# Transposing the quantised down-weight pieces by DMA into an SBUF buffer instead of on TensorE through a PSUM bank

A Trainium2 kernel in raw Bass, reviewed for correctness before it was run.

## The reference

~~~python
import numpy as np
import jax
import jax.numpy as jnp
def _softmax(x, axis=-1):
    return jax.nn.softmax(x, axis=axis)
def _gelu(x):
    return jax.nn.gelu(x, approximate=True)
def _silu(x):
    return jax.nn.silu(x)
def _sigmoid(x):
    return jax.nn.sigmoid(x)
def _layernorm(x, axis=-1, eps=1e-05):
    m = jnp.mean(x, axis=axis, keepdims=True)
    v = jnp.var(x, axis=axis, keepdims=True)
    return (x - m) / jnp.sqrt(v + eps)
def _scatter_add(tgt, idx, src, axis=0):
    return tgt.at[idx].add(src)
def _segment_sum(src, seg, n):
    return jax.ops.segment_sum(src, seg, n)
kernel_name = 'mk_cond_seq_d2_seqx_r2_607cf9'
def setup_inputs(seed: int=0):
    np.random.seed(seed)
    _w = jnp.asarray
    def _rec_inputs():
        import jax
        import jax.numpy as jnp
        _rk = jax.random.key(seed)
        x = -0.0003929 + 0.9999 * jax.random.normal(jax.random.fold_in(_rk, 1), (4, 1024, 512), jnp.float32)
        _lenS = 1024 - jax.random.randint(jax.random.fold_in(_rk, 7), (4,), 0, max(1, 1024 // 4) + 1, jnp.int32)
        _lenS2 = 1024 - jax.random.randint(jax.random.fold_in(_rk, 8), (4,), 0, max(1, 1024 // 4) + 1, jnp.int32)
        cond_256 = -0.0209273 + 1.04763 * jax.random.normal(jax.random.fold_in(_rk, 11), (4, 128), jnp.float32)
        return (x, cond_256)
    x, cond_256 = _rec_inputs()
    def _L0_cond_setup():
        import jax, jax.numpy as jnp
        import numpy as np
        EPS = 1e-06
        def act_quant(x):
            scale = 127.0 / jnp.clip(jnp.max(jnp.abs(x), axis=-1, keepdims=True), 1e-05, None)
            return jnp.clip(jnp.round(x * scale), -128.0, 127.0) / scale
        def weight_quant(w):
            scale = 1.0 / jnp.clip(jnp.mean(jnp.abs(w)), 1e-05, None)
            return jnp.clip(jnp.round(w * scale), -1.0, 1.0) / scale
        key = jax.random.key(seed)
        k0, k1, k2, k3, k4 = jax.random.split(key, 5)
        B, S, D, FF, C = (4, 2048, 512, 2048, 128)
        return {'x': jax.random.normal(k0, (B, S, D), jnp.float32), 'cond': jax.random.normal(k1, (B, C), jnp.float32), 'norm_w': jax.random.normal(k2, (D, C), jnp.float32) * 0.02, 'up_w': jax.random.normal(k3, (2 * FF, D), jnp.float32) * 0.02, 'down_w': jax.random.normal(k4, (D, FF), jnp.float32) * 0.02}
    _L0_cond_all = _L0_cond_setup()
    _L0_cond_in = {k: v for k, v in _L0_cond_all.items() if k in ('norm_w', 'up_w', 'down_w')}
    del _L0_cond_all
    def _L1_cond_setup():
        import jax, jax.numpy as jnp
        import numpy as np
        DIM = 512
        BN = 128
        H = 128
        DELTA_SCALE = 0.1
        key = jax.random.key(seed)
        ks = jax.random.split(key, 10)
        B, L = (16, 1024)
        def init(k, shape, fan_in):
            bound = 1.0 / np.sqrt(fan_in)
            return jax.random.uniform(k, shape, jnp.float32, -bound, bound)
        return {'x': jax.random.normal(ks[0], (B, L, DIM), jnp.float32), 'h_lang': jax.random.normal(ks[1], (B, H), jnp.float32), 'Wd': init(ks[2], (BN, DIM), DIM), 'bd': init(ks[3], (BN,), DIM), 'Wu': init(ks[4], (DIM, BN), BN), 'bu': init(ks[5], (DIM,), BN), 'Wdd': init(ks[6], (BN * DIM, H), H), 'bdd': init(ks[7], (BN * DIM,), H), 'Wdu': init(ks[8], (DIM * BN, H), H), 'bdu': init(ks[9], (DIM * BN,), H)}
    _L1_cond_all = _L1_cond_setup()
    _L1_cond_in = {k: v for k, v in _L1_cond_all.items() if k in ('Wd', 'bd', 'Wu', 'bu', 'Wdd', 'bdd', 'Wdu', 'bdu')}
    del _L1_cond_all
    return {'x': x, 'cond_256': cond_256, 'L0_cond_norm_w': _L0_cond_in['norm_w'], 'L0_cond_up_w': _L0_cond_in['up_w'], 'L0_cond_down_w': _L0_cond_in['down_w'], 'L1_cond_Wd': _L1_cond_in['Wd'], 'L1_cond_bd': _L1_cond_in['bd'], 'L1_cond_Wu': _L1_cond_in['Wu'], 'L1_cond_bu': _L1_cond_in['bu'], 'L1_cond_Wdd': _L1_cond_in['Wdd'], 'L1_cond_bdd': _L1_cond_in['bdd'], 'L1_cond_Wdu': _L1_cond_in['Wdu'], 'L1_cond_bdu': _L1_cond_in['bdu']}
def reference(x, cond_256, L0_cond_norm_w, L0_cond_up_w, L0_cond_down_w, L1_cond_Wd, L1_cond_bd, L1_cond_Wu, L1_cond_bu, L1_cond_Wdd, L1_cond_bdd, L1_cond_Wdu, L1_cond_bdu):
    import jax
    import jax.numpy as jnp
    def _L0_cond_ref(x, cond, norm_w, up_w, down_w):
        import jax, jax.numpy as jnp
        import numpy as np
        EPS = 1e-06
        def act_quant(x):
            scale = 127.0 / jnp.clip(jnp.max(jnp.abs(x), axis=-1, keepdims=True), 1e-05, None)
            return jnp.clip(jnp.round(x * scale), -128.0, 127.0) / scale
        def weight_quant(w):
            scale = 1.0 / jnp.clip(jnp.mean(jnp.abs(w)), 1e-05, None)
            return jnp.clip(jnp.round(w * scale), -1.0, 1.0) / scale
        scale = cond @ norm_w.T + 1.0
        ms = jnp.mean(x * x, axis=-1, keepdims=True)
        h = x * (scale[:, None, :] * jax.lax.rsqrt(ms + EPS))
        u = h @ up_w.T
        val, gate = jnp.split(u, 2, axis=-1)
        h = val * jax.nn.gelu(gate, approximate=False)
        hq = h + jax.lax.stop_gradient(act_quant(h) - h)
        wq = down_w + jax.lax.stop_gradient(weight_quant(down_w) - down_w)
        y = hq @ wq.T
        return y + x
    def _L1_cond_ref(x, h_lang, Wd, bd, Wu, bu, Wdd, bdd, Wdu, bdu):
        import jax, jax.numpy as jnp
        import numpy as np
        DIM = 512
        BN = 128
        H = 128
        DELTA_SCALE = 0.1
        B, L, D = x.shape
        dWd = ((h_lang @ Wdd.T + bdd) * DELTA_SCALE).reshape(B, BN, D)
        dWu = ((h_lang @ Wdu.T + bdu) * DELTA_SCALE).reshape(B, D, BN)
        Wd_b = Wd + dWd
        Wu_b = Wu + dWu
        down = jax.nn.relu(jnp.einsum('bld,bnd->bln', x, Wd_b) + bd)
        up = jnp.einsum('bln,bdn->bld', down, Wu_b) + bu
        return x + up
    x = _L0_cond_ref(x, cond_256, L0_cond_norm_w, L0_cond_up_w, L0_cond_down_w)
    x = _L1_cond_ref(x, cond_256, L1_cond_Wd, L1_cond_bd, L1_cond_Wu, L1_cond_bu, L1_cond_Wdd, L1_cond_bdd, L1_cond_Wdu, L1_cond_bdu)
    return x
_drawn_inputs = setup_inputs
def setup_inputs(seed=0):
    import zlib
    import numpy as np
    out = dict(_drawn_inputs(seed))
    spreads = {}
    factors = {'L1_cond_bd': 5.009}
    for name, (base, spread) in spreads.items():
        noise = np.random.default_rng([zlib.crc32(name.encode()), seed]).standard_normal(out[name].shape)
        drawn = base * np.exp(spread * noise) if base else spread * noise
        out[name] = jnp.asarray(drawn.astype(out[name].dtype))
    for name, factor in factors.items():
        out[name] = (out[name] * factor).astype(out[name].dtype)
    return out
~~~

## The kernel before

This version passed the check below.

Parts that the change does not touch are left out, as marked.

~~~python
from contextlib import ExitStack
import concourse.bass as bass
from concourse import mybir
F32 = mybir.dt.float32
F16 = mybir.dt.float16
BF16 = mybir.dt.bfloat16
F8 = mybir.dt.float8e4
I32 = mybir.dt.int32
ALU = mybir.AluOpType
ACT = mybir.ActivationFunctionType
AX = mybir.AxisListType
P = 128
ROUND = 1.5 * 2.0 ** 23
DELTA_SCALE = 0.1
EPS = 1e-6
X_BITS = 9
W_BITS = 14
def conditioned_block(nc, x, cond, norm_w, up_w, down_w, Wd, bd, Wu, bu, Wdd, bdd, Wdu, bdu, out):
    NB, L, D = x.shape
    C = cond.shape[1]
    FF = down_w.shape[1]
    BN = Wd.shape[0]
    N = NB * L
    CH = 512
    NCH = N // CH
    TT = CH // P
    KD = D // P
    FT = FF // P
    HB = C // 32
    GROUPS = 16
    UNITS, NAT, NATT = 128, 3, 5
    assert C == P and BN == P and D == CH and L == 2 * CH and NB == 4 and FT == 16 and TT == 4 and KD == 4
    xt = x.rearrange("b l d -> (b l) d")
    ot = out.rearrange("b l d -> (b l) d")
    x1_dram = nc.dram_tensor("x1_scratch", (N, D), F32, kind="Internal").ap()
    delta_dram = nc.dram_tensor("delta_scratch", (GROUPS, P, 512), F32, kind="Internal").ap()
    delta_of = delta_dram.rearrange("g (t q b) (y k m) -> y b (g t) k q m", t=4, q=8, b=NB, y=2, k=2)
    def rows(ap, c):
        return ap[bass.ds(c * CH, CH), :].rearrange("(t p) d -> p t d", p=P)
    with ExitStack() as ctx:
        def sb(name, shape, dt):
            return ctx.enter_context(nc.sbuf_tensor(name, shape, dt))
        def sem(name):
            return ctx.enter_context(nc.semaphore(name))
        w_hi_reg = sb("w_hi", [P, KD * FF], F32)
        w_lo_reg = sb("w_lo", [P, KD * FF], F32)
        w_hi = w_hi_reg[:, :].bitcast(F16).rearrange("p (k f) -> p k f", k=KD)
        w_lo = w_lo_reg[:, :].bitcast(F16).rearrange("p (k f) -> p k f", k=KD)
        wqT = sb("wqT", [P, FT, D], F8)
        base_wd = sb("base_wd", [P, KD * BN], F32)
        base_wu = sb("base_wu", [P, D], F32)
        h = sb("h", [P, FT, CH], F32)
        qreg = sb("qreg", [P, FT * CH // 2], F32)
        q = qreg[:, :].bitcast(BF16).rearrange("p (f t) -> p f t", f=FT)
        x_split = sb("x_split", [P, 2, KD * CH], F32)
        x_halves = x_split[:, :, :].bitcast(F16).rearrange("p a (v k t) -> p a v k t", v=2, k=KD)
        xh = x_halves[:, :, 0]
        xl = x_halves[:, :, 1]
        xn = sb("xn", [P, TT, D], F32)
        xn_lo = xn[:, :, :].bitcast(F16)[:, :, 0:D]
        xn_hi = sb("xn_hi", [P, TT, D], F16)
        sc_row = sb("sc_row", [P, D], F32)
        xr = sb("xr", [P, 2, D], F32)
        g = sb("g", [P, 2, CH], F32)
        absrun = sb("absrun", [P, CH], F32)
        s_bc = sb("s_bc", [P, CH], F32)
        delta_reg = sb("delta_reg", [P, NAT + NATT, 1024], F32)
        nat = delta_reg[:, 0:NAT, :].rearrange("p s (k e) -> p s k e", k=2)
        natT = delta_reg[:, NAT:, :].rearrange("p s (k a m) -> p s k a m", k=2, a=HB)
        stage = sb("stage", [P, 512], F32)
        bu_bc = sb("bu_bc", [P, D], F32)
        identf = sb("identf", [P, P], F32)
        identb = sb("identb", [P, P], BF16)
        ones = sb("ones", [P, P], F32)
        cond_rows = sb("cond_rows", [NB, C], F32)
# ... lines 76 to 104 left out
        bank = [ctx.enter_context(nc.psum_tensor(f"bank{i}", [P, 512], F32)) for i in range(8)]
        GATE, VAL = [bank[0], bank[1]], [bank[2], bank[3]]
        Y, HY, TA, TB = bank[4:8]
# ... lines 108 to 110 left out
        def piece(p):
            o = 3072 + (p % 2) * 512
            return qreg[:, o:o + 512]
        def piece_q(p):
            return s_bc[:, :].bitcast(BF16)[:, (p % 2) * 512:(p % 2 + 1) * 512]
        def down_rows(dt):
# ... lines 117 to 121 left out
        def x_bank(k):
            return (GATE[0], TA, VAL[0], HY)[k]
        x1_buf = [xn, x_split[:, 0, :].rearrange("p (t d) -> p t d", t=TT)]
        x1T = w_hi_reg[:, 0:2 * KD * CH].rearrange("p (a k t) -> p a k t", a=2, k=KD)
        out_buf = w_hi_reg[:, 2 * KD * CH:].rearrange("p (a t d) -> p a t d", a=2, t=TT)
        down_T = w_lo_reg[:, 0:2 * CH].rearrange("p (a t) -> p a t", a=2)
        delta_d = delta_reg[:, 0:2, :].rearrange("p s e -> p (s e)").rearrange("p (b d) -> p b d", b=NB)
        delta_u = delta_reg[:, 2:4, :].rearrange("p s e -> p (s e)").rearrange("p (k b n) -> p k b n", k=KD, b=NB)
        wd_all = delta_reg[:, 4:6, :].rearrange("p s e -> p (s e)").rearrange("p (b c) -> p b c", b=NB)
        wu_all = delta_reg[:, 6:8, :].rearrange("p s e -> p (s e)").rearrange("p (b d) -> p b d", b=NB)
        x1_bank = [GATE[0], VAL[0], GATE[1], VAL[1]]
        up_bank = [HY, TB, Y, TB]
        down_bank = [TA, HY] + [TA] * (NCH - 2)
        cond_rep = xr[0:NB, 0, :]
        ident_ready, consts_ready = sem("ident_ready"), sem("consts_ready")
        small_in, base_in, cond_in = sem("small_in"), sem("base_in"), sem("cond_in")
        setup_pe, setup_act, setup_dve = (sem(n) for n in ("setup_pe", "setup_act", "setup_dve"))
        max_turned, max_found, max_spread = sem("max_turned"), sem("max_found"), sem("max_spread")
        desc_done, cond_spread, cond_turned, cond_copied, cond_ready, sc_copied = (sem(n) for n in ("desc_done", "cond_spread", "cond_turned", "cond_copied", "cond_ready", "sc_copied"))
        nat_in = [sem(f"nat_in{t}") for t in range(NAT)]
        upn_in = [sem(f"upn_in{i}") for i in range(3)]
        w_squared, w_expd, w_scaled, w_turned = sem("w_squared"), sem("w_expd"), sem("w_scaled"), sem("w_turned")
        w_hi_done, w_lo_done = sem("w_hi_done"), sem("w_lo_done")
        rows_in = [sem(f"rows_in{i}") for i in range(4)]
        rows_summed = sem("rows_summed")
        piece_in = [sem(f"piece_in{i}") for i in range(2)]
        piece_biased, piece_quant, mean_step, base_done = (sem(n) for n in (
            "piece_biased", "piece_quant", "mean_step", "base_done"))
        x0_in = [sem(f"x0_in{t}") for t in range(TT)]
        x_in, x_squared, ms_done, x_rstd, x_scaled = sem("x_in"), sem("x_squared"), sem("ms_done"), sem("x_rstd"), sem("x_scaled")
        ta_full, ta_freed, x_hi_done, x_lo_done, x_turned = (sem(n) for n in (
            "ta_full", "ta_freed", "x_hi_done", "x_lo_done", "x_turned"))
        gate_full, val_full, gelu_done, h_done, abs_done, max_done = (sem(n) for n in (
            "gate_full", "val_full", "gelu_done", "h_done", "abs_done", "max_done"))
        absrun_turned, max_read, scale_step, s_turned, s_bc_done = (sem(n) for n in (
            "absrun_turned", "max_read", "scale_step", "s_turned", "s_bc_done"))
        h_scaled, q_done = sem("h_scaled"), sem("q_done")
        nat_turned, delta_mm, stage_full, stage_free = (sem(n) for n in (
            "nat_turned", "delta_mm", "stage_full", "stage_free"))
        delta_back, delta_turned, layers_ready = (sem(n) for n in ("delta_back", "delta_turned", "layers_ready"))
        xr_in = [sem(f"xr_in{i}") for i in range(2)]
        xr_last = [sem(f"xr_last{t}") for t in range(TT)]
        x1_out = [sem(f"x1_out{i}") for i in range(2)]
        y_full, y_done = sem("y_full"), sem("y_done")
        bu_in, bd_in = sem("bu_in"), sem("bd_in")
        x1_in = [sem(f"x1_in{i}") for i in range(2)]
        x1_turned, x1T_done = sem("x1_turned"), sem("x1T_done")
        round_added, q_done_act = sem("round_added"), sem("q_done_act")
        x1_biased, down_full, relu_done, up_full, up_done = (sem(n) for n in (
            "x1_biased", "down_full", "relu_done", "up_full", "up_done"))
        out_done = [sem(f"out_done{i}") for i in range(2)]
        TA_BASE = KD
        TA_SC = TA_BASE + 2
        TA_MEAN = TA_SC + 1
        TA_PIECE = TA_MEAN + 1
        TA0 = TA_PIECE + FT // 2
        def squares_in(c, j):
            return [t for t, a in enumerate((0, 0, 1, 1) if is_first(c) else (2, 3, 4, 5)) if a == j]
        def scalings_in(c, j):
            return [t for t, a in enumerate((5, 5, 6, 6) if is_first(c) else (8, 9, 10, 11)) if a == j]
        def lower_in(c, j):
            return [t for t, a in enumerate((6, 6, 7, 7) if is_first(c) else (9, 10, 11, 12)) if a == j]
        def turns_in(c, j):
            return [t for t, a in enumerate((7, 7, 8, 8) if is_first(c) else (10, 11, 12, 13)) if a == j]
        def row_in(c, j):
            return c + 1 < NCH and ((is_first(c) and j == 4) or (c % 2 == 1 and j == 2))
        def ta_row(b):
            return TA0 + b - 1 if b else TA_SC
        def mean_slot(c):
            return 1 if is_first(c) else 5
        def is_first(c):
            return c == 0
        def is_last(c):
            return c == NCH - 1
        def x_rows(c, t):
            return g[:, t - 2, :] if is_last(c) and t >= 2 else xr[:, t % 2, :]
        block = ctx.enter_context(nc.Block())
        def units_at(c, j):
# ... lines 200 to 212 left out
        def _(sp):
            def load_x(c):
                if c == 1:
                    sp.wait_ge(ta_full, KD)
                else:
                    sp.wait_ge(x_turned, 32 * TT * (c - 1))
                sp.dma_start(xn[:, :, :], rows(xt, c)).then_inc(x_in, 16)
            def turn_x(n, t):
                cols = slice(t * P, (t + 1) * P)
                sp.wait_ge(x_hi_done, KD + TT * (n - 1) + t + 1)
                sp.dma_start(xh[:, n % 2, :, cols], xn_hi[:, t, :], transpose=True).then_inc(x_turned, 16)
                sp.wait_ge(x_lo_done, TT * (n - 1) + t + 1)
                sp.dma_start(xl[:, n % 2, :, cols], xn_lo[:, t, :], transpose=True).then_inc(x_turned, 16)
            def load_up(jj):
                if jj >= 3:
                    sp.wait_ge(w_turned, 2 * (jj - 2))
                for i in range(2):
                    r = (jj + FT * i) * P
                    sp.dma_start(upn(jj, i), up_w[r:r + P, :]).then_inc(upn_in[jj % 3], 16)
            def load_rows(dt):
                if dt == 3:
                    sp.wait_ge(rows_summed, 4)
                sp.dma_start(down_rows(dt), down_w[dt * P:(dt + 1) * P, :]).then_inc(rows_in[dt], 16)
            def load_pieces(i):
                for p in (2 * i, 2 * i + 1):
                    if i == 0 and p == 0:
                        sp.wait_ge(ta_full, TA_BASE + 2)
                    if i > 0:
                        sp.wait_ge(piece_quant, 4 * (i - 1) + 3 + p % 2)
                    dt, fb = p // 4, p % 4
                    sp.dma_start(piece(p), down_w[dt * P:(dt + 1) * P, fb * 512:(fb + 1) * 512]).then_inc(piece_in[p % 2], 16)
            def load_nat(u):
                m, t = u // 4, u % 4
                src = (Wdd, Wdu)[m % 2].rearrange("(a u p e) h -> u p a (e h)", a=2, p=P, e=4)[4 * (m // 2) + t]
                if u >= NAT:
                    sp.wait_ge(nat_turned, u - NAT + 1)
                sp.dma_start(nat[:, u % NAT, :, :], src).then_inc(nat_in[u % NAT], 16)
            def store_stage(m):
                sp.wait_ge(stage_full, m // 2 + 2)
                sp.dma_start(delta_dram[m // 2, :, :], stage[:, :]).then_inc(stage_free, 16)
            def load_deltas():
                sp.wait_ge(stage_free, 16 * (GROUPS + 1))
                sp.wait_ge(nat_turned, UNITS)
                for b in range(NB):
                    for k in range(2):
                        sp.dma_start(delta_d[64 * k:64 * k + 64, b, :], delta_of[0, b, :, k, 0:4, :]).then_inc(delta_back, 16)
                    for k in range(KD):
                        part = delta_of[1, b, 32 * (k % 2):32 * (k % 2) + 32, k // 2, 0:4, :]
                        sp.dma_start(delta_u[:, k, b, :], part).then_inc(delta_back, 16)
            def load_xr(c, t):
                if t >= 2:
                    sp.wait_ge(x1_out[t % 2], 16 * (2 * c + 1))
                sp.dma_start(xr[:, t % 2, :], xt[bass.ds(c * CH + t * P, P), :]).then_inc(xr_in[t % 2], 16)
            def load_last_xr(t):
# ... lines 267 to 283 left out
            def run(c, par, b):
                first, last = is_first(c), b is None
                for j in range(FT):
                    if first and j < FT - 4:
                        load_up(j + 4)
                    if not last and not first and j == 1:
                        load_x(c + 1)
                    if not last:
                        for t in turns_in(c, j):
                            turn_x(c + 1, t)
                    if last and j == 4:
                        sp.wait_ge(x_turned, 32 * TT * c)
                        load_x1(0, 0)
                        sp.wait_ge(val_full, FT * c)
                        load_x1(1, 1)
                    if first and j == 4:
                        load_rows(3)
                        load_pieces(0)
                    if first and 7 <= j < 14:
                        load_pieces(j - 6)
                    if first and j == 11:
                        for u in range(NAT):
                            load_nat(u)
                    for u in units_at(c, j):
                        if u + NAT < UNITS:
                            load_nat(u + NAT)
                    if not first:
                        if j in (7, 8):
                            load_xr(c - 1, j - 7)
                        if 10 <= j < 10 + TT:
                            store_x1(c - 1, j - 10)
                        if j in (11, 12):
                            load_xr(c - 1, j - 9)
                    for m in batch_at(c, j):
                        if m % 2 == 1:
                            store_stage(m)
                    if last and j == 6:
                        load_deltas()
            sp.dma_start(cond_rows[:, :], cond).then_inc(cond_in, 16)
            sp.dma_start(g[:, 0, :].rearrange("p (k c) -> p k c", k=KD),
                         norm_w.rearrange("(k p) c -> p k c", p=P)).then_inc(small_in, 16)
            for t in range(TT):
                sp.dma_start(xn[:, t, :], xt[t * P:(t + 1) * P, :]).then_inc(x0_in[t], 16)
            load_up(0)
            load_up(1)
            load_up(2)
            load_rows(0)
            sp.dma_start(base[0], Wd).then_inc(base_in, 16)
            sp.wait_ge(cond_turned, 1)
# ... lines 333 to 367 left out
        def _(pool):
            pool.memset(identf[:, :], 0.0).then_inc(ident_ready, 1)
            pool.memset(identb[:, :], 0.0).then_inc(ident_ready, 1)
            pool.wait_ge(ident_ready, 2)
            for m in (identf, identb):
                pool.affine_select(out=m[:, :], in_=m[:, :], compare_op=ALU.not_equal, fill=1.0, base=0,
                                   pattern=[[-1, P]], channel_multiplier=1).then_inc(ident_ready, 1)
# ... lines 375 to 398 left out
        def _(act):
# ... lines 400 to 406 left out
            def x_hi_first(k):
                if k == 0:
                    act.wait_ge(sc_copied, 1)
                act.wait_ge(ta_full, k + 1)
                act.activation(xh[:, 0, k, :], x_bank(k)[:, :], ACT.Copy, scale=sc_now[:, k:k + 1]).then_inc(x_hi_done, 1)
            def x_high(n, t):
                act.wait_ge(x_scaled, TT * n + t + 1)
                if t == 0 and n > 1:
                    act.wait_ge(x_turned, 32 * TT * (n - 1))
                act.activation(xn_hi[:, t, :], xn[:, t, :], ACT.Copy).then_inc(x_hi_done, 1)
            def copy_row(b):
                act.wait_ge(ta_full, ta_row(b) + 1)
                if b > 0:
                    act.wait_ge(x_scaled, TT * 2 * b)
                act.activation(sc_row[:, :], TA[:, :], ACT.Copy).then_inc(ta_freed, 1)
            def w_square(jj):
                act.wait_ge(upn_in[jj % 3], 32 * (jj // 3 + 1))
                for i in range(2):
                    m = 2 * jj + i
                    if m > 0:
                        act.wait_ge(w_squared, m)
                    act.activation(xr[:, 1, :], upn(jj, i), ACT.Square, accum_out=wss[:, m:m + 1]).then_inc(w_squared, 1)
            def w_hi_half(jj):
                for i in range(2):
                    m, ft = 2 * jj + i, jj + FT * i
                    act.wait_ge(w_turned, m + 1)
                    act.activation(w_hi[:, :, ft * P:(ft + 1) * P],
                                   w_bank(jj)[i][:, :].rearrange("p (k f) -> p k f", k=KD), ACT.Copy).then_inc(w_hi_done, 1)
            def copy_pieces(i):
                dt, f0 = i // 2, 8 * (i % 2)
                act.wait_ge(ta_full, TA_PIECE + i + 1)
                act.activation(wqT[:, f0:f0 + 8, dt * P:(dt + 1) * P],
                               TA[:, :].bitcast(BF16).rearrange("p (f d) -> p f d", f=8), ACT.Copy, saturate=False).then_inc(ta_freed, 1)
            def round_pair(c, k0):
                for k in (k0, k0 + 1):
                    act.wait_ge(h_scaled, FT * c + k + 1)
                    act.activation(h[:, k, :], h[:, k, :], ACT.Copy, bias=ROUND).then_inc(round_added, 1)
                for k in (k0, k0 + 1):
                    act.wait_ge(round_added, FT * c + k + 1)
                    act.activation(q[:, k, :], h[:, k, :], ACT.Copy, bias=-ROUND).then_inc(q_done, 1)
            def copy_scales(c):
                act.wait_ge(s_turned, c + 1)
                act.activation(s_bc[:, :], TB[:, :], ACT.Copy).then_inc(s_bc_done, 1)
            def read_sums(m):
                act.wait_ge(delta_mm, m + 2)
                act.wait_ge(stage_free, 16 * (m // 2 + 1))
                act.activation(stage[:, :], HY[:, :], ACT.Copy).then_inc(stage_full, 1)
            def run(c, par, b):
                first, last = is_first(c), b is None
                for j in range(FT):
                    n = FT * c + j
                    act.wait_ge(gate_full, n + 1)
                    if first:
                        act.wait_ge(desc_done, max(1, j - 1))
                    if not (first and j < 2):
# ... lines 462 to 481 left out
                    if first and 7 <= j < 15:
                        for p in (2 * (j - 7), 2 * (j - 7) + 1):
                            act.wait_ge(piece_in[p % 2], 16 * (p // 2 + 1))
                            if p == 0:
                                act.wait_ge(mean_step, 3)
                            act.activation(piece(p), piece(p), ACT.Copy, scale=wtot[:, 2:3], bias=ROUND).then_inc(piece_biased, 1)
                    if first and j >= 8:
                        copy_pieces(j - 8)
# ... lines 490 to 499 left out
            act.wait_ge(setup_pe, 1)
            act.activation(g[:, 1, :], GATE[0][:, :], ACT.Copy).then_inc(setup_act, 1)
            for t in range(TT - 2):
                square_x(0, 0, t)
# ... lines 504 to 511 left out
            def copy_x1(c, par, slices=range(KD)):
                if not (c < 2) and 0 in slices:
                    act.wait_ge(down_full, c - 1)
                for k in slices:
                    act.wait_ge(x1_turned, KD * c + k + 1)
                    act.activation(x1T[:, par, k, :], x1_bank[k][:, :], ACT.Copy).then_inc(x1T_done, 1)
            def relu_down(c, par):
                act.wait_ge(down_full, c + 1)
# ... lines 520 to 522 left out
            def round_tiles(m0, m1):
                for m in range(m0, m1):
                    k = 2 * m + 1
                    act.wait_ge(h_scaled, FT * (NCH - 1) + k + 1)
                    act.activation(h[:, k, :], h[:, k, :], ACT.Copy, bias=ROUND).then_inc(round_added, 1)
                    act.wait_ge(round_added, FT * (NCH - 1) + m + 1)
                    act.activation(q[:, k, :], h[:, k, :], ACT.Copy, bias=-ROUND).then_inc(q_done_act, 1)
            act.wait_ge(bd_in, 16)
            copy_x1(0, 0)
# ... lines 532 to 545 left out
        def _(dve):
# ... lines 547 to 576 left out
            def x_lo_first(k):
# ... lines 578 to 580 left out
                dve.scalar_tensor_tensor(xl[:, 0, k, :], x_bank(k)[:, :], sc_now[:, k:k + 1], xh[:, 0, k, :],
                                         ALU.mult, ALU.subtract).then_inc(ta_freed, 1)
            def scale_x(n, t, b):
                if t == 0:
                    dve.wait_ge(x_rstd, n + 1)
                    dve.wait_ge(ta_freed, ta_row(b) + 1)
                dve.scalar_tensor_tensor(xn[:, t, :], xn[:, t, :], rstd[:, t:t + 1], sc_row[:, :],
                                         ALU.mult, ALU.mult).then_inc(x_scaled, 1)
            def x_lower(n, t):
                dve.wait_ge(x_hi_done, KD + TT * (n - 1) + t + 1)
                dve.tensor_tensor(xn_lo[:, t, :], xn[:, t, :], xn_hi[:, t, :], ALU.subtract).then_inc(x_lo_done, 1)
            def finish_max(c):
                dve.wait_ge(absrun_turned, c + 1)
                dve.tensor_reduce(m4[:, :], TB[:, :].rearrange("p (t f) -> p t f", t=TT), AX.X, ALU.max).then_inc(max_read, 1)
                dve.wait_ge(max_read, c + 1)
                dve.tensor_scalar(mc[:, :], m4[:, :], 1e-5, None, ALU.max).then_inc(scale_step, 1)
                dve.wait_ge(scale_step, 4 * c + 1)
                dve.reciprocal(rs[:, :], mc[:, :]).then_inc(scale_step, 1)
                dve.wait_ge(scale_step, 4 * c + 2)
                dve.tensor_scalar(s4[:, :], rs[:, :], 127.0, None, ALU.mult).then_inc(scale_step, 1)
                dve.tensor_scalar(fy[:, :], mc[:, :], wtot[:, 3:4], None, ALU.mult).then_inc(scale_step, 1)
            def quantise(c, k0):
                if k0 == 0:
                    dve.wait_ge(s_bc_done, c + 1)
                for k in (k0, k0 + 1):
                    dve.tensor_tensor(h[:, k, :], h[:, k, :], s_bc[:, :], ALU.mult).then_inc(h_scaled, 1)
            def quant_pieces(i):
                for p in (2 * i, 2 * i + 1):
                    dve.wait_ge(piece_biased, p + 1)
                    dve.tensor_scalar(piece(p), piece(p), ROUND + 1.0, ROUND - 1.0, ALU.min, ALU.max).then_inc(piece_quant, 1)
                if i > 0:
                    dve.wait_ge(ta_full, TA_PIECE + i)
                for p in (2 * i, 2 * i + 1):
                    dve.wait_ge(piece_quant, 4 * i + 1 + p % 2)
                    dve.tensor_scalar(piece_q(p), piece(p), ROUND, None, ALU.subtract).then_inc(piece_quant, 1)
            def turn_nat(u):
                t = u % NATT
                dve.wait_ge(nat_in[u % NAT], 16 * (u // NAT + 1))
                if u >= NATT:
                    dve.wait_ge(delta_mm, (u - NATT) // 4 + 2)
                for kk in range(2):
                    last = dve.transpose(natT[:, t, kk, :, :].rearrange("p a (r e) -> p e a r", e=4), nat[:, u % NAT, kk, :])
                last.then_inc(nat_turned, 1)
            def absolute_max(c, j):
                n = FT * c + j
                dve.wait_ge(abs_done, n + 1)
                if j == 0:
                    dve.tensor_copy(absrun[:, :], g[:, 0, :]).then_inc(max_done, 1)
                else:
                    dve.wait_ge(max_done, n)
                    dve.tensor_tensor(absrun[:, :], absrun[:, :], g[:, j % 2, :], ALU.max).then_inc(max_done, 1)
            def layer_of_batch(b):
                dve.wait_ge(delta_turned, 2 * b + 1)
                dve.scalar_tensor_tensor(wd_all[:, b, :], HY[:, :], DELTA_SCALE, base_wd[:, :],
# ... lines 635 to 651 left out
            def run(c, par, b):
                first, last = is_first(c), b is None
                for j in range(FT):
# ... lines 655 to 670 left out
                    if first and j == 2:
                        dve.wait_ge(ta_full, TA_BASE + 1)
                        dve.tensor_copy(base_wd[:, :], TA[:, :]).then_inc(ta_freed, 1)
                    if first and j == 3:
                        dve.wait_ge(ta_full, TA_BASE + 2)
                        dve.tensor_copy(base_wu[:, :], TA[:, :]).then_inc(ta_freed, 1)
                    if first and j == 7:
                        dve.wait_ge(ta_full, TA_MEAN + 1)
                        dve.tensor_scalar(wtot[:, 1:2], TA[:, 0:1], 1.0 / (D * FF), 1e-5, ALU.mult,
                                          ALU.max).then_inc(ta_freed, 1)
                        dve.wait_ge(ta_freed, TA_MEAN + 1)
                        dve.reciprocal(wtot[:, 2:3], wtot[:, 1:2]).then_inc(mean_step, 1)
                        dve.tensor_scalar(wtot[:, 3:4], wtot[:, 1:2], 1.0 / 127.0, None, ALU.mult).then_inc(mean_step, 1)
# ... lines 684 to 792 left out
            for c in range(2, NCH):
                add_up(c, c % 2)
        @block.tensor
        def _(pe):
            def turn_w(jj):
                for i in range(2):
                    m = 2 * jj + i
                    pe.wait_ge(w_scaled, m + 1)
                    if jj == 1:
                        pe.wait_ge(setup_dve, 4)
                    if jj == 2:
                        pe.wait_ge(w_lo_done, i + 1)
                    if jj > 2:
                        pe.wait_ge(w_lo_done, m - 1)
                    for k in range(KD):
                        mm = pe.transpose(w_bank(jj)[i][:, k * P:(k + 1) * P], upn(jj, i)[:, k * P:(k + 1) * P], identf[:, :])
                    mm.then_inc(w_turned, 1)
            def spread_row(b):
                pe.wait_ge(ta_freed, ta_row(b))
                for k in range(KD):
                    mm = pe.transpose(TA[:, k * P:(k + 1) * P], sc[:, k, b:b + 1].to_broadcast([P, P]), identf[:, :])
                mm.then_inc(ta_full, 1)
            def turn_pieces(i):
                pe.wait_ge(piece_quant, 4 * i + 4)
                pe.wait_ge(ta_freed, TA_PIECE + i)
                for p in (2 * i, 2 * i + 1):
                    for a in range(4):
                        o = (4 * (p % 2) + a) * P
                        mm = pe.transpose(TA[:, :].bitcast(BF16)[:, o:o + P], piece_q(p)[:, a * P:(a + 1) * P], identb[:, :])
                mm.then_inc(ta_full, 1)
            def up_products(par, ft, bank, done, x_waits=False):
                cols = slice(ft * P, (ft + 1) * P)
                for k in range(KD):
                    if x_waits:
                        pe.wait_ge(ta_freed, k + 1)
                    pe.matmul(bank[:, :], w_hi[:, k, cols], xh[:, par, k, :], start=(k == 0), stop=False)
                    pe.matmul(bank[:, :], w_hi[:, k, cols], xl[:, par, k, :], start=False, stop=False)
                    mm = pe.matmul(bank[:, :], w_lo[:, k, cols], xh[:, par, k, :], start=False, stop=(k == KD - 1))
                mm.then_inc(done, 1)
            def delta_products(m):
                pe.wait_ge(nat_turned, 4 * m + 4)
                if m % 2 == 0:
                    pe.wait_ge(stage_full, m // 2 + 1)
                cols = slice(256 * (m % 2), 256 * (m % 2) + 256)
                for a in range(HB):
                    for t in range(4):
                        mm = pe.matmul(HY[32 * t:32 * t + 32, cols], cond_diag[:, a, :], natT[:, (4 * m + t) % NATT, :, a, :],
                                       start=(a == 0), stop=(a == HB - 1))
                mm.then_inc(delta_mm, 1)
            def turn_deltas(b):
                if b == 0:
                    pe.wait_ge(delta_back, 16 * NB * (2 + KD))
# ... lines 845 to 848 left out
                for k in range(KD):
                    mm = pe.transpose(HY[:, k * P:(k + 1) * P], delta_d[:, b, k * P:(k + 1) * P], identf[:, :])
                mm.then_inc(delta_turned, 1)
                if b > 0:
                    pe.wait_ge(layers_ready, 2 * b)
                for k in range(KD):
                    mm = pe.transpose(TB[:, k * P:(k + 1) * P], delta_u[:, k, b, :], identf[:, :])
                mm.then_inc(delta_turned, 1)
            def turn_absrun(c):
                pe.wait_ge(max_done, FT * (c + 1))
                if c == NCH - 1:
                    pe.wait_ge(layers_ready, 2 * NB)
                for t in range(TT):
                    mm = pe.transpose(TB[:, t * P:(t + 1) * P], absrun[:, t * P:(t + 1) * P], identf[:, :])
                mm.then_inc(absrun_turned, 1)
            def spread_scales(c):
                pe.wait_ge(scale_step, 4 * c + 3)
                for t in range(TT):
                    mm = pe.transpose(TB[:, t * P:(t + 1) * P], s4[:, t:t + 1].to_broadcast([P, P]), identf[:, :])
                mm.then_inc(s_turned, 1)
            def down_products(c, t):
                if t == 0:
                    pe.wait_ge(ta_freed, TA0)
                    pe.wait_ge(q_done, FT * (c + 1))
                if t > 0:
                    pe.wait_ge(y_done, TT * c + t)
                for f in range(FT):
                    mm = pe.matmul(Y[:, :], q[:, f, t * P:(t + 1) * P], wqT[:, f, :], start=(f == 0), stop=(f == FT - 1))
                mm.then_inc(y_full, 1)
            def last_down_products():
                for f in range(FT):
                    if f % 2 == 0:
                        pe.wait_ge(q_done, FT * (NCH - 1) + f // 2 + 1)
                    else:
                        pe.wait_ge(q_done_act, f // 2 + 1)
                    for t in range(TT):
                        mm = pe.matmul(x1_bank[t][:, :], q[:, f, t * P:(t + 1) * P], wqT[:, f, :], start=(f == 0), stop=(f == FT - 1))
                        if f == FT - 1:
                            mm.then_inc(y_full, 1)
            def run(c, par, b):
                first, last = is_first(c), b is None
                if not first:
                    pe.wait_ge(x_turned, 32 * TT * c)
                    pe.wait_ge(h_done, FT * c - 1)
                for j in range(FT):
# ... lines 894 to 905 left out
                    if first and j in (2, 3):
                        if j == 2:
                            pe.wait_ge(base_done, 2)
                        pe.wait_ge(ta_freed, TA_BASE + j - 2)
                        for k in range(KD):
                            mm = pe.transpose(TA[:, k * P:(k + 1) * P], base[2 * (j - 2)][:, k * P:(k + 1) * P], identf[:, :])
                        mm.then_inc(ta_full, 1)
                    if first and j == 0:
                        turn_w(1)
                    if first and j + 2 < FT:
                        turn_w(j + 2)
                    if first and j == 7:
                        pe.wait_ge(mean_step, 1)
                        pe.wait_ge(ta_freed, TA_MEAN)
                        pe.matmul(TA[:, 0:1], ones[:, :], wtot[:, 0:1], start=True, stop=True).then_inc(ta_full, 1)
                    if not (first and j < 2):
                        pe.wait_ge(h_done, n - 1)
                    up_products(par, j, VAL[j % 2], val_full)
                    if not first and j == 0:
                        spread_scales(c - 1)
                    if row_in(c, j):
                        spread_row(b)
                    if first and j >= 8:
                        turn_pieces(j - 8)
                    if not first and 9 <= j < 9 + TT:
                        down_products(c - 1, j - 9)
            def keep_busy(count):
                for _ in range(count):
                    pe.matmul(Y[:, 0:P], identb[:, :], identb[:, :], start=True, stop=True)
            pe.wait_ge(ident_ready, 4)
            pe.wait_ge(cond_in, 16)
            pe.wait_ge(cond_spread, 1)
            pe.transpose(VAL[0][:, 0:NB], cond_rows[:, :], identf[0:NB, 0:NB]).then_inc(delta_mm, 1)
            for a in range(HB):
                mm = pe.transpose(VAL[0][:, NB * (a + 1):NB * (a + 2)], cond_rep[:, a * P:(a + 1) * P], identf[0:NB, 0:NB])
            mm.then_inc(cond_turned, 1)
            keep_busy(5)
            pe.wait_ge(small_in, 16)
            for k in range(KD):
                mm = pe.transpose(GATE[0][:, k * P:(k + 1) * P], g[:, 0, k * P:(k + 1) * P], identf[:, :])
            mm.then_inc(setup_pe, 1)
            keep_busy(6)
            pe.wait_ge(setup_act, 1)
            pe.wait_ge(cond_copied, 2)
            for k in range(KD):
                mm = pe.matmul(GATE[1][:, k * NB:(k + 1) * NB], g[:, 1, k * P:(k + 1) * P], condT[:, :], start=True, stop=True)
            mm.then_inc(setup_pe, 1)
            keep_busy(6)
            pe.wait_ge(setup_dve, 3)
            pe.wait_ge(consts_ready, 3)
            pe.matmul(VAL[1][0:1, 0:P], absmax[:, :], identf[:, :], start=True, stop=True).then_inc(max_turned, 1)
            keep_busy(6)
            pe.wait_ge(max_found, 2)
            pe.matmul(VAL[1][:, P:P + 1], ones[0:1, :], max_diag[:, :], start=True, stop=True).then_inc(max_spread, 1)
            keep_busy(10)
            for t in range(TT):
                pe.wait_ge(x_scaled, t + 1)
                for k in range(KD):
                    mm = pe.transpose(x_bank(k)[:, t * P:(t + 1) * P], xn[:, t, k * P:(k + 1) * P], identf[:, :])
                    if t == TT - 1:
                        mm.then_inc(ta_full, 1)
            turn_w(0)
            chunks(run)
# ... lines 969 to 989 left out
            def up_layer(c, b, par):
                pe.wait_ge(relu_done, c + 1)
                for t in range(TT):
# ... lines 993 to 998 left out
                    pe.matmul(up_bank[t][:, :], down_T[:, par, t * P:(t + 1) * P],
                              wu_all[:, b, :],
                              start=True, stop=True).then_inc(up_full, 1)
            turn_x1(0, 0, 0)
            turn_absrun(NCH - 1)
# ... lines 1004 to 1020 left out
INPUTS = ["x", "cond_256", "L0_cond_norm_w", "L0_cond_up_w", "L0_cond_down_w", "L1_cond_Wd", "L1_cond_bd", "L1_cond_Wu",
          "L1_cond_bu", "L1_cond_Wdd", "L1_cond_bdd", "L1_cond_Wdu", "L1_cond_bdu"]
def kernel(**inputs):
    import numpy as np
    import concourse.bacc as bacc
    from concourse.bass_utils import run_bass_kernel_spmd
    nc = bacc.Bacc("TRN2", target_bir_lowering=False, num_devices=1)
    arrays, args = {}, []
    for name in INPUTS:
        a = np.ascontiguousarray(inputs[name])
        arrays[f"in_{name}"] = a
        args.append(nc.dram_tensor(f"in_{name}", a.shape, mybir.dt.from_np(a.dtype), kind="ExternalInput").ap())
    out = nc.dram_tensor("out_y", arrays["in_x"].shape, F32, kind="ExternalOutput").ap()
# ... lines 1034 to 1037 left out
~~~

## The change

The eight pairs of ternary down-weight pieces were transposed by TensorE into bank TA, and ScalarE copied them from there to fp8 in `wqT`. The change issues these transposes from the sync queue as DMA transposes from `piece_q(p)` into a new two-half bf16 buffer, `pieceT`. ScalarE then copies `pieceT` into `wqT`. This takes work off TensorE and shortens the chain of hand-overs on TA, with `piece_turned` and `wq_done` replacing the piece share of `ta_full` and `ta_freed`.

~~~diff
--- before.py
+++ after.py
@@ -46,8 +46,9 @@
         w_lo_reg = sb("w_lo", [P, KD * FF], F32)
         w_hi = w_hi_reg[:, :].bitcast(F16).rearrange("p (k f) -> p k f", k=KD)
         w_lo = w_lo_reg[:, :].bitcast(F16).rearrange("p (k f) -> p k f", k=KD)
         wqT = sb("wqT", [P, FT, D], F8)
+        pieceT = sb("pieceT", [P, 2, 4, P], BF16)
         base_wd = sb("base_wd", [P, KD * BN], F32)
         base_wu = sb("base_wu", [P, D], F32)
         h = sb("h", [P, FT, CH], F32)
         qreg = sb("qreg", [P, FT * CH // 2], F32)
@@ -146,8 +147,9 @@
         rows_summed = sem("rows_summed")
         piece_in = [sem(f"piece_in{i}") for i in range(2)]
         piece_biased, piece_quant, mean_step, base_done = (sem(n) for n in (
             "piece_biased", "piece_quant", "mean_step", "base_done"))
+        piece_turned, wq_done = sem("piece_turned"), sem("wq_done")
         x0_in = [sem(f"x0_in{t}") for t in range(TT)]
         x_in, x_squared, ms_done, x_rstd, x_scaled = sem("x_in"), sem("x_squared"), sem("ms_done"), sem("x_rstd"), sem("x_scaled")
         ta_full, ta_freed, x_hi_done, x_lo_done, x_turned = (sem(n) for n in (
             "ta_full", "ta_freed", "x_hi_done", "x_lo_done", "x_turned"))
@@ -172,10 +174,9 @@
         out_done = [sem(f"out_done{i}") for i in range(2)]
         TA_BASE = KD
         TA_SC = TA_BASE + 2
         TA_MEAN = TA_SC + 1
-        TA_PIECE = TA_MEAN + 1
-        TA0 = TA_PIECE + FT // 2
+        TA0 = TA_MEAN + 1
         def squares_in(c, j):
             return [t for t, a in enumerate((0, 0, 1, 1) if is_first(c) else (2, 3, 4, 5)) if a == j]
         def scalings_in(c, j):
             return [t for t, a in enumerate((5, 5, 6, 6) if is_first(c) else (8, 9, 10, 11)) if a == j]
@@ -240,8 +241,14 @@
                     if i > 0:
                         sp.wait_ge(piece_quant, 4 * (i - 1) + 3 + p % 2)
                     dt, fb = p // 4, p % 4
                     sp.dma_start(piece(p), down_w[dt * P:(dt + 1) * P, fb * 512:(fb + 1) * 512]).then_inc(piece_in[p % 2], 16)
+            def turn_pieces(i):
+                for p in (2 * i, 2 * i + 1):
+                    sp.wait_ge(piece_quant, 4 * i + 3 + p % 2)
+                    if i > 0:
+                        sp.wait_ge(wq_done, i)
+                    sp.dma_start(pieceT[:, p % 2, :, :], piece_q(p), transpose=True).then_inc(piece_turned, 16)
             def load_nat(u):
                 m, t = u // 4, u % 4
                 src = (Wdd, Wdu)[m % 2].rearrange("(a u p e) h -> u p a (e h)", a=2, p=P, e=4)[4 * (m // 2) + t]
                 if u >= NAT:
@@ -306,8 +313,10 @@
                             load_nat(u)
                     for u in units_at(c, j):
                         if u + NAT < UNITS:
                             load_nat(u + NAT)
+                    if first and j >= 8:
+                        turn_pieces(j - 8)
                     if not first:
                         if j in (7, 8):
                             load_xr(c - 1, j - 7)
                         if 10 <= j < 10 + TT:
@@ -433,11 +442,11 @@
                     act.activation(w_hi[:, :, ft * P:(ft + 1) * P],
                                    w_bank(jj)[i][:, :].rearrange("p (k f) -> p k f", k=KD), ACT.Copy).then_inc(w_hi_done, 1)
             def copy_pieces(i):
                 dt, f0 = i // 2, 8 * (i % 2)
-                act.wait_ge(ta_full, TA_PIECE + i + 1)
+                act.wait_ge(piece_turned, 32 * (i + 1))
                 act.activation(wqT[:, f0:f0 + 8, dt * P:(dt + 1) * P],
-                               TA[:, :].bitcast(BF16).rearrange("p (f d) -> p f d", f=8), ACT.Copy, saturate=False).then_inc(ta_freed, 1)
+                               pieceT[:, :, :, :].rearrange("p a f d -> p (a f) d"), ACT.Copy, saturate=False).then_inc(wq_done, 1)
             def round_pair(c, k0):
                 for k in (k0, k0 + 1):
                     act.wait_ge(h_scaled, FT * c + k + 1)
                     act.activation(h[:, k, :], h[:, k, :], ACT.Copy, bias=ROUND).then_inc(round_added, 1)
@@ -608,9 +617,9 @@
                 for p in (2 * i, 2 * i + 1):
                     dve.wait_ge(piece_biased, p + 1)
                     dve.tensor_scalar(piece(p), piece(p), ROUND + 1.0, ROUND - 1.0, ALU.min, ALU.max).then_inc(piece_quant, 1)
                 if i > 0:
-                    dve.wait_ge(ta_full, TA_PIECE + i)
+                    dve.wait_ge(piece_turned, 32 * i)
                 for p in (2 * i, 2 * i + 1):
                     dve.wait_ge(piece_quant, 4 * i + 1 + p % 2)
                     dve.tensor_scalar(piece_q(p), piece(p), ROUND, None, ALU.subtract).then_inc(piece_quant, 1)
             def turn_nat(u):
@@ -811,16 +820,8 @@
                 pe.wait_ge(ta_freed, ta_row(b))
                 for k in range(KD):
                     mm = pe.transpose(TA[:, k * P:(k + 1) * P], sc[:, k, b:b + 1].to_broadcast([P, P]), identf[:, :])
                 mm.then_inc(ta_full, 1)
-            def turn_pieces(i):
-                pe.wait_ge(piece_quant, 4 * i + 4)
-                pe.wait_ge(ta_freed, TA_PIECE + i)
-                for p in (2 * i, 2 * i + 1):
-                    for a in range(4):
-                        o = (4 * (p % 2) + a) * P
-                        mm = pe.transpose(TA[:, :].bitcast(BF16)[:, o:o + P], piece_q(p)[:, a * P:(a + 1) * P], identb[:, :])
-                mm.then_inc(ta_full, 1)
             def up_products(par, ft, bank, done, x_waits=False):
                 cols = slice(ft * P, (ft + 1) * P)
                 for k in range(KD):
                     if x_waits:
@@ -867,9 +868,9 @@
                     mm = pe.transpose(TB[:, t * P:(t + 1) * P], s4[:, t:t + 1].to_broadcast([P, P]), identf[:, :])
                 mm.then_inc(s_turned, 1)
             def down_products(c, t):
                 if t == 0:
-                    pe.wait_ge(ta_freed, TA0)
+                    pe.wait_ge(wq_done, FT // 2)
                     pe.wait_ge(q_done, FT * (c + 1))
                 if t > 0:
                     pe.wait_ge(y_done, TT * c + t)
                 for f in range(FT):
@@ -924,10 +925,8 @@
                     if not first and j == 0:
                         spread_scales(c - 1)
                     if row_in(c, j):
                         spread_row(b)
-                    if first and j >= 8:
-                        turn_pieces(j - 8)
                     if not first and 9 <= j < 9 + TT:
                         down_products(c - 1, j - 9)
             def keep_busy(count):
                 for _ in range(count):
~~~

## The check

The check is the build for the chip, then a run in the instruction-level simulator with its race detector on. The run must end, and the outputs must be finite and agree with the reference within bounds. The ways it can end:

A. it passes
B. a data race: two accesses to the same memory (SBUF, PSUM or DRAM) that nothing orders, a PSUM bank conflict among them
C. a semaphore race: a wait that different increments can meet, or an increment or clear that is not ordered with a wait and can change what the wait sees
D. deadlock or hang: instructions wait on each other for ever, whether the build finds the cycle, the simulator stops, or the run times out
E. NaN or inf turns up in an output or on the way
F. wrong values: finite, but they differ from the reference by more than the check allows
G. a read of memory that was never written or still holds another tile's data, or an access out of bounds
H. the build refuses the kernel: no space, an operand or instruction that the hardware rules do not allow, or a check of the builder such as low-precision accumulation
I. the chip stops the program with an error

## The review, before the run

**Order on the sync queue (least trusted).** `turn_pieces` now runs on SP, the in-order queue that also issues `load_pieces`. In the first chunk, trip `j` runs `load_pieces(j - 6)` for `7 <= j < 14`. Later in the same trip it runs `turn_pieces(j - 8)` for `j >= 8`.

The relevant waits are:
- `load_pieces(i)` waits `sp.wait_ge(piece_quant, 4 * (i - 1) + 3 + p % 2)`.
- `quant_pieces(i)` on DVE raises `piece_quant` to 4i+1 and 4i+2 with the clamps. It then waits `dve.wait_ge(piece_turned, 32 * i)` for i > 0. The subtracts then give 4i+3 and 4i+4.
- Only `turn_pieces` increments `piece_turned`, by 16 per DMA.

With numbers:
- j=4: `load_pieces(0)` starts. `quant_pieces(0)` has no `piece_turned` wait and brings `piece_quant` to 4.
- j=7: `load_pieces(1)` needs 3 and 4, which are met.
- j=8: `load_pieces(2)`, p=4, needs `piece_quant >= 7`.
- DVE in `quant_pieces(1)` reaches 6, then waits for `piece_turned >= 32`.
- That 32 comes from the two DMAs of `turn_pieces(0)`, which SP issues in trip 8 after `load_pieces(2)`.

SP waits for DVE at 7 while `piece_quant` stands at 6, and DVE waits for SP at 32 while `piece_turned` stands at 0. No other instruction increments either semaphore. ScalarE joins the wait at j=8 in `copy_pieces(0)`, on `piece_turned >= 32`, and TensorE follows. In the old code DVE waited on `ta_full`, which TensorE raised independently of SP, so the same `load_pieces` order was harmless. Issuing `turn_pieces(j - 8)` ahead of `load_pieces(j - 6)` would break the cycle.

**`piece_q` (`s_bc`).** DVE writes it and the DMA reads it. RAW is ordered by `piece_quant >= 4i+3+p%2`, which matches the subtract of exactly that piece. Reuse is ordered by `piece_turned >= 32*i`. Later `copy_scales` follows `copy_pieces(7)` on ScalarE. The conditions are right; only their place in the queue is wrong.

**`pieceT`.** The DMA writes it and ScalarE reads it after `piece_turned >= 32*(i+1)`. Overwriting waits for `wq_done >= i`. Both are sufficient.

**Shared semaphore.** Two DMAs per trip share `piece_turned`, but every wait needs the full total. Trip i+1 cannot start until trip i has completed, because DVE's wait stands between them. No wait can be met by a mixture of trips.

**TA counters.** TensorE's piece fills and ScalarE's piece releases are both removed, and `TA0` becomes `TA_MEAN + 1`. `spread_row` and `copy_row` use `ta_row(b)`, so they shift together. `down_products` now waits `wq_done >= FT // 2`, which is 8 and equals the eight `copy_pieces` calls.

**Layout.** The destination `[P, 4, P]` and source `[P, 512]` have the shape of the existing `turn_x` DMA transpose. `pieceT[q, p%2, a, d]` holds row d, column 128a+q. `(a f)` flattens to eight blocks starting at `f0 = 8 * (i % 2)`, which agrees with p = 4·dt + fb.

**Transpose rules.** The Trainium skill's page "DMA: Bandwidth & Descriptors" asks for a 2-byte dtype, an SBUF destination, a partition count that is a multiple of 16 and a HWDGE queue. All hold. Both transpose users are on SP, so there is one transposing stream.

**Space.** `pieceT` adds 2 KiB per partition. The visible tensors before it sum to about 204 KiB, against about 208 KiB usable. The hidden ones look like small per-partition statistics, so it should fit, with little margin.

**Numerics.** Values −1, 0 and 1 are exact in bf16 and fp8.

Chances: A 2%, B 1%, C 1%, D 90%, E 0.5%, F 1%, G 0.5%, H 3.5%, I 0.5%.

Forecast: D

## The result

The version deadlocked.

~~~text
DeadlockException: Deadlock detected!
simulate(): machine quiescent with 12 timeline(s) still parked — deadlock:
  core 0 I-1081: parked on SemWait { wait: SyncWait { sync_type: semaphore, id: 140, ant_name: Some("piece_turned"), wait_mode: sem_ge_imm, wait_value: Some(32), wait_reg: None }, receive_overhead_ns: 8 }
  core 0 I-1084: parked on DeviceAcquire { device: Engine { engine: Activation, component: WAIT_STAGE }, role: OTHER, parts: DeviceParts { mask: 65535, mode: 0 } }
  core 0 I-132: parked on SemWait { wait: SyncWait { sync_type: semaphore, id: 137, ant_name: Some("piece_quant"), wait_mode: sem_ge_imm, wait_value: Some(7), wait_reg: None }, receive_overhead_ns: 0 }
  core 0 I-2842: parked on SemWait { wait: SyncWait { sync_type: semaphore, id: 140, ant_name: Some("piece_turned"), wait_mode: sem_ge_imm, wait_value: Some(32), wait_reg: None }, receive_overhead_ns: 11 }
  core 0 I-5389: parked on SemWait { wait: SyncWait { sync_type: semaphore, id: 125, ant_name: Some("w_scaled"), wait_mode: sem_ge_imm, wait_value: Some(25), wait_reg: None }, receive_overhead_ns: 12 }
  core 0 I-806: parked on SemWait { wait: SyncWait { sync_type: semaphore, id: 148, ant_name: Some("ms_done"), wait_mode: sem_ge_imm, wait_value: Some(3), wait_reg: None }, receive_overhead_ns: 35 }
  core 0 I-808: parked on DeviceAcquire { device: Engine { engine: Pool, component: WAIT_STAGE }, role: OTHER, parts: DeviceParts { mask: 65535, mode: 0 } }
  core 0 I-810: parked on DeviceAcquire { device: Engine { engine: Pool, component: WAIT_STAGE }, role: OTHER, parts: DeviceParts { mask: 65535, mode: 0 } }
  core 0 I-812: parked on DeviceAcquire { device: Engine { engine: Pool, component: WAIT_STAGE }, role: OTHER, parts: DeviceParts { mask: 65535, mode: 0 } }
  core 0 I-814: parked on DeviceAcquire { device: Engine { engine: Pool, component: WAIT_STAGE }, role: OTHER, parts: DeviceParts { mask: 65535, mode: 0 } }
  core 0 I-816: parked on DeviceAcquire { device: Engine { engine: Pool, component: WAIT_STAGE }, role: OTHER, parts: DeviceParts { mask: 65535, mode: 0 } }
  core 0 I-819: parked on DeviceAcquire { device: Engine { engine: Pool, component: WAIT_STAGE }, role: OTHER, parts: DeviceParts { mask: 65535, mode: 0 } }
  Core 0: SP waits for DVE, DVE waits for SP.
  Core 0: SP is stuck at I-132 (DMACopy, kernel.py:244): piece_quant (Sem137) is 6 and must be >= 7. DVE I-2843 (TensorScalarPtr, kernel.py:624) would add 1, but comes 1 instruction after I-2842, where DVE is stuck; 25 more instructions would add to it.
[cut]
~~~

## The repair

A later version passed the same check. Against the failing version:

~~~diff
--- before.py
+++ after.py
@@ -300,28 +300,28 @@
                             turn_x(c + 1, t)
                     if last and j == 4:
                         sp.wait_ge(x_turned, 32 * TT * c)
                         load_x1(0, 0)
                         sp.wait_ge(val_full, FT * c)
                         load_x1(1, 1)
                     if first and j == 4:
                         load_rows(3)
                         load_pieces(0)
+                    if first and j >= 8:
+                        turn_pieces(j - 8)
                     if first and 7 <= j < 14:
                         load_pieces(j - 6)
                     if first and j == 11:
                         for u in range(NAT):
                             load_nat(u)
                     for u in units_at(c, j):
                         if u + NAT < UNITS:
                             load_nat(u + NAT)
-                    if first and j >= 8:
-                        turn_pieces(j - 8)
                     if not first:
                         if j in (7, 8):
                             load_xr(c - 1, j - 7)
                         if 10 <= j < 10 + TT:
                             store_x1(c - 1, j - 10)
                         if j in (11, 12):
                             load_xr(c - 1, j - 9)
                     for m in batch_at(c, j):
                         if m % 2 == 1:
~~~

## Which parts matter

Each of these was run through the same check:

- only the part of the repair at lines 309 to 309 (from `if first and 7 <= j < 14:`) of the failing version: failed with a data race ("RaceCondition: Single-core race (core 0) / WRITE(pieceT) without proper synchronization with prior op READ(pieceT) which is Activation instruction #94, but this WRITE is only synchronized with Activation instructions through #93. The current op is SDMA packets on HWDGE queue of SP (qSPDynamicHW) engines 0,1,2,3,4,5,6,7,8,9,10,11,12,13,14,15 (#59 on engine 0). / Prior Instruction I-1127 : ACT Activation wait:S[piece_turned]>=32 out=[dt.float8e4@wqT_set:[[8192, 128], [512, 8], [1, 128]]] in=[dt.bfloat16@pieceT_set:[[1024, 128], [1, 1024]], 0, 1, 0] func=Ac")
- only the part of the repair at lines 317 to 318 (from `if first and j >= 8:`) of the failing version: deadlocked, as before

## Why

**The fault.** In the first chunk's trip `j`, the SP queue runs `load_pieces(j - 6)` first (`if first and 7 <= j < 14:`). Further down the same trip it runs `turn_pieces(j - 8)` (`if first and j >= 8:`). SP issues in order, so a wait inside the load holds back every transpose DMA behind it.

**The arithmetic.** The counts before the stop are:

- `quant_pieces(0)` has no `piece_turned` wait, so it raises `piece_quant` to 4.
- In trip 7, `load_pieces(1)` needs 3 and 4 and passes.
- ScalarE biases pieces 2 and 3, and the two clamps of `quant_pieces(1)` bring `piece_quant` to 6.
- DVE then reaches `dve.wait_ge(piece_turned, 32 * i)` with i = 1 and needs 32. Its two subtracts, which would give 7 and 8, come after that wait.

In trip 8, `load_pieces(2)` with p = 4 waits for `piece_quant` >= 4·1 + 3 + 0 = 7. The only code that increments `piece_turned` is `turn_pieces`. Its first call, `turn_pieces(0)`, stands on SP after this load in the same trip. So SP waits for a DVE subtract that comes just after DVE's wait, and DVE waits for an SP transfer that comes after SP's wait.

The tool reports this: SP is at I-132 with `piece_quant` at 6 and 7 required. DVE is at I-2842, parked on `piece_turned` >= 32, one instruction before I-2843, which would add the missing 1. I-1081 is parked on the same 32. The only other wait for that value is ScalarE's `copy_pieces(0)`. I-5389, on `w_scaled` >= 25, matches `turn_w` with m = 24. Its link to the cycle, and that of the parked `ms_done` wait, run through lines left out, but neither is needed to explain the cycle.

The version before ran the same load order safely. There DVE waited on `ta_full`, which TensorE raised once `piece_quant` had reached 4 and `ta_freed` had reached `TA_PIECE`. Moving the transpose to SP put the producer of DVE's wait behind a consumer of DVE's output in one queue.

**The repair.** It moves `turn_pieces(j - 8)` in front of `load_pieces(j - 6)`. In trip 8, `turn_pieces(0)` needs only 3 and 4, which are present. Its two DMAs bring `piece_turned` to 32, DVE reaches 7 and 8, and `load_pieces(2)` passes. In trip 9, `turn_pieces(1)` needs 7, 8 and `wq_done` >= 1, all without `load_pieces(3)`. This removes the cycle itself and weakens no wait.

The part runs show that insertion and deletion are one move:

- Deletion alone leaves no call of `turn_pieces`, so nothing raises `piece_turned`, and it still deadlocked.
- Insertion alone calls `turn_pieces` twice per trip and failed with a race on `pieceT`. `turn_pieces(0)` has no `wq_done` wait, so its second call can overwrite what `copy_pieces(0)` reads. The printed prior read, an activation waiting for `piece_turned` >= 32, fits that. That second call comes after `load_pieces(2)` on SP, so the run had passed the old stopping point.

The new buffer, the counter renumbering and the `down_products` wait have no part in the fault, since the repair leaves them as they were.

## On a chip

Yes: the two in-order instruction streams would wait on each other for ever, and the run would be expected to end in a timeout. This rests on the waits and increments in the code, and on the Trainium skill's "Debugging Trainium Hangs", which lists unsatisfiable semaphore waits as a cause of kernel hangs; no chip run is shown.

## The review in hindsight

The review found the fault and forecast the right letter. The deciding step was to write down SP's order inside one trip and set the counts against it: "SP waits for DVE at 7 while `piece_quant` stands at 6, and DVE waits for SP at 32 while `piece_turned` stands at 0." The tool reports the same 6 against 7 at the SP load and the same wait for 32 on DVE.

It also explained why the old order was harmless, namely that TensorE raised `ta_full` independently of SP. It named the reordering that the repair makes. It kept the fault apart from the wait conditions with "The conditions are right; only their place in the queue is wrong", and the repair changes no condition. Its estimate that `pieceT` fits was confirmed, since the repaired version with the buffer passed. No real flaw shows.

## What to carry to other kernels

When a step moves from one engine to another queue, check its place in that queue as well as its wait conditions. List what the queue already waits for ahead of the new step, and see whether any of those waits needs the new step's own result through another engine. Work one trip with real counter values, because here every wait threshold was right and only the order was wrong. A move must both insert and delete: the insertion alone raced on the buffer, and the deletion alone still deadlocked.
